# Start-up reordering: split query-weight load, separate bias semaphores, explicit first-layernorm slots for the first three chunks

A Trainium2 kernel in raw Bass, reviewed for correctness before it was run.

## The reference

~~~python
import numpy as np
import jax
import jax.numpy as jnp
def _softmax(x, axis=-1):
    return jax.nn.softmax(x, axis=axis)
def _gelu(x):
    return jax.nn.gelu(x, approximate=True)
def _silu(x):
    return jax.nn.silu(x)
def _sigmoid(x):
    return jax.nn.sigmoid(x)
def _layernorm(x, axis=-1, eps=1e-05):
    m = jnp.mean(x, axis=axis, keepdims=True)
    v = jnp.var(x, axis=axis, keepdims=True)
    return (x - m) / jnp.sqrt(v + eps)
def _scatter_add(tgt, idx, src, axis=0):
    return tgt.at[idx].add(src)
def _segment_sum(src, seg, n):
    return jax.ops.segment_sum(src, seg, n)
kernel_name = 'mk_xattn_ffn_d1_seqx_r2_6088c4'
def setup_inputs(seed: int=0):
    np.random.seed(seed)
    _w = jnp.asarray
    def _rec_inputs():
        import jax
        import jax.numpy as jnp
        _rk = jax.random.key(seed)
        x = -0.0002928 + 1 * jax.random.normal(jax.random.fold_in(_rk, 1), (2, 2048, 512), jnp.float32)
        _lenS = 2048 - jax.random.randint(jax.random.fold_in(_rk, 7), (2,), 0, max(1, 2048 // 4) + 1, jnp.int32)
        _lenS2 = 128 - jax.random.randint(jax.random.fold_in(_rk, 8), (2,), 0, max(1, 128 // 4) + 1, jnp.int32)
        _ctx_1024P = jax.random.normal(jax.random.fold_in(_rk, 11), (2, 16, 512), jnp.float32)
        _ctx_1024c = jax.random.dirichlet(jax.random.fold_in(_rk, 511), 0.3 * jnp.ones((16,), jnp.float32), (2, 128))
        _ctx_1024t = jnp.einsum('bsk,bkd->bsd', _ctx_1024c, _ctx_1024P)
        _ctx_1024t = _ctx_1024t * jax.lax.rsqrt(jnp.mean(jnp.square(_ctx_1024t)) + 1e-12) * 0.953939
        ctx_1024 = -1.39393e-06 + 0.999914 * (_ctx_1024t + 0.3 * jax.random.normal(jax.random.fold_in(_rk, 611), (2, 128, 512), jnp.float32))
        _validS = jnp.arange(2048)[None, :] < _lenS[:, None]
        _validS2 = jnp.arange(128)[None, :] < _lenS2[:, None]
        _causal = jnp.tril(jnp.ones((2048, 2048), dtype=bool))
        mask_Bx1xSxS2_fk0 = jnp.where(jnp.broadcast_to(_validS2[:, None, None, :], (2, 1, 2048, 128)), 0.0, 1.0).astype(jnp.float32)
        return (x, ctx_1024, mask_Bx1xSxS2_fk0)
    x, ctx_1024, mask_Bx1xSxS2_fk0 = _rec_inputs()
    def _L0_xattn_setup():
        import jax, jax.numpy as jnp
        import numpy as np
        MODEL_SIZE = 512
        H = 16
        KEY_SIZE = MODEL_SIZE // H
        key = jax.random.key(seed)
        ks = jax.random.split(key, 12)
        B, Q, K, D = (2, 1024, 1024, MODEL_SIZE)
        s = 1.0 / np.sqrt(D)
        inp = {'decoder_output': jax.random.normal(ks[0], (B, Q, D), jnp.float32), 'encoder_output': jax.random.normal(ks[1], (B, K, D), jnp.float32), 'mask': jax.random.randint(ks[2], (B, 1, Q, K), 0, 2).astype(jnp.float32), 'wq_w': jax.random.normal(ks[3], (D, D), jnp.float32) * s, 'wq_b': jnp.zeros((D,), jnp.float32), 'wk_w': jax.random.normal(ks[4], (D, D), jnp.float32) * s, 'wk_b': jnp.zeros((D,), jnp.float32), 'wv_w': jax.random.normal(ks[5], (D, D), jnp.float32) * s, 'wv_b': jnp.zeros((D,), jnp.float32), 'wo_w': jax.random.normal(ks[6], (D, D), jnp.float32) * s, 'wo_b': jnp.zeros((D,), jnp.float32)}
        return inp
    _L0_xattn_all = _L0_xattn_setup()
    _L0_xattn_in = {k: v for k, v in _L0_xattn_all.items() if k in ('wq_w', 'wq_b', 'wk_w', 'wk_b', 'wv_w', 'wv_b', 'wo_w', 'wo_b')}
    del _L0_xattn_all
    def _L0_ffn_setup():
        import jax, jax.numpy as jnp
        import numpy as np
        B, N, D = (4, 1024, 512)
        SPARSITY = 0.01
        key = jax.random.key(seed)
        k1, k2, k3 = jax.random.split(key, 3)
        x = jax.random.normal(k1, (B, N, D), dtype=jnp.float32)
        spatial = jax.random.normal(k2, (D, D), dtype=jnp.float32) * 0.02
        freq = jnp.fft.fft(spatial, axis=-1)
        k = int(D * SPARSITY)
        mag = jnp.abs(freq)
        kth = jax.lax.top_k(mag, k)[0][:, -1:]
        w_sparse = jnp.where(mag >= kth, freq, 0.0 + 0j)
        bias = jax.random.normal(k3, (D,), dtype=jnp.float32) * 0.01
        return {'x': x, 'w_freq_real': jnp.real(w_sparse).astype(jnp.float32), 'w_freq_imag': jnp.imag(w_sparse).astype(jnp.float32), 'bias': bias}
    _L0_ffn_all = _L0_ffn_setup()
    _L0_ffn_in = {k: v for k, v in _L0_ffn_all.items() if k in ('w_freq_real', 'w_freq_imag', 'bias')}
    del _L0_ffn_all
    return {'x': x, 'ctx_1024': ctx_1024, 'mask_Bx1xSxS2_fk0': mask_Bx1xSxS2_fk0, 'L0_xattn_wq_w': _L0_xattn_in['wq_w'], 'L0_xattn_wq_b': _L0_xattn_in['wq_b'], 'L0_xattn_wk_w': _L0_xattn_in['wk_w'], 'L0_xattn_wk_b': _L0_xattn_in['wk_b'], 'L0_xattn_wv_w': _L0_xattn_in['wv_w'], 'L0_xattn_wv_b': _L0_xattn_in['wv_b'], 'L0_xattn_wo_w': _L0_xattn_in['wo_w'], 'L0_xattn_wo_b': _L0_xattn_in['wo_b'], 'L0_ffn_w_freq_real': _L0_ffn_in['w_freq_real'], 'L0_ffn_w_freq_imag': _L0_ffn_in['w_freq_imag'], 'L0_ffn_bias': _L0_ffn_in['bias']}
def reference(x, ctx_1024, mask_Bx1xSxS2_fk0, L0_xattn_wq_w, L0_xattn_wq_b, L0_xattn_wk_w, L0_xattn_wk_b, L0_xattn_wv_w, L0_xattn_wv_b, L0_xattn_wo_w, L0_xattn_wo_b, L0_ffn_w_freq_real, L0_ffn_w_freq_imag, L0_ffn_bias):
    import jax
    import jax.numpy as jnp
    def _L0_xattn_ref(decoder_output, encoder_output, mask, wq_w, wq_b, wk_w, wk_b, wv_w, wv_b, wo_w, wo_b):
        import jax, jax.numpy as jnp
        import numpy as np
        MODEL_SIZE = 512
        H = 16
        KEY_SIZE = MODEL_SIZE // H
        B, Qs, D = decoder_output.shape
        Ks = encoder_output.shape[1]
        q = decoder_output @ wq_w + wq_b
        k = encoder_output @ wk_w + wk_b
        v = encoder_output @ wv_w + wv_b
        q = q.reshape(B, Qs, H, KEY_SIZE).transpose(0, 2, 1, 3)
        k = k.reshape(B, Ks, H, KEY_SIZE).transpose(0, 2, 1, 3)
        v = v.reshape(B, Ks, H, KEY_SIZE).transpose(0, 2, 1, 3)
        score = jnp.einsum('bhqd,bhkd->bhqk', q, k) / jnp.sqrt(jnp.asarray(KEY_SIZE, (score_dtype := q.dtype)))
        score = score * mask
        score = jnp.where(score == 0, jnp.asarray(-1000000000.0, score_dtype), score)
        alignment = jax.nn.softmax(score, axis=-1)
        context = jnp.einsum('bhqk,bhkd->bhqd', alignment, v)
        context = context.transpose(0, 2, 1, 3).reshape(B, Qs, D)
        return context @ wo_w + wo_b
    def _L0_ffn_ref(x, w_freq_real, w_freq_imag, bias):
        import jax, jax.numpy as jnp
        import numpy as np
        B, N, D = (4, 1024, 512)
        SPARSITY = 0.01
        w = jax.lax.complex(w_freq_real, w_freq_imag)
        x_freq = jnp.fft.fft(x, axis=-1)
        y_freq = jnp.einsum('bnd,do->bno', x_freq, w)
        y = jnp.real(jnp.fft.ifft(y_freq, axis=-1))
        return y + bias
    x = x + _L0_xattn_ref(_layernorm(x, axis=-1), ctx_1024, mask_Bx1xSxS2_fk0, L0_xattn_wq_w, L0_xattn_wq_b, L0_xattn_wk_w, L0_xattn_wk_b, L0_xattn_wv_w, L0_xattn_wv_b, L0_xattn_wo_w, L0_xattn_wo_b)
    x = x + _L0_ffn_ref(_layernorm(x, axis=-1), L0_ffn_w_freq_real, L0_ffn_w_freq_imag, L0_ffn_bias)
    return x
_drawn_inputs = setup_inputs
def setup_inputs(seed=0):
    import zlib
    import numpy as np
    out = dict(_drawn_inputs(seed))
    spreads = {'L0_xattn_wq_b': (0.0, 0.439),
     'L0_xattn_wk_b': (0.0, 0.8),
     'L0_xattn_wv_b': (0.0, 0.1),
     'L0_xattn_wo_b': (0.0, 0.1)}
    factors = {'L0_ffn_bias': 8.0}
    for name, (base, spread) in spreads.items():
        noise = np.random.default_rng([zlib.crc32(name.encode()), seed]).standard_normal(out[name].shape)
        drawn = base * np.exp(spread * noise) if base else spread * noise
        out[name] = jnp.asarray(drawn.astype(out[name].dtype))
    for name, factor in factors.items():
        out[name] = (out[name] * factor).astype(out[name].dtype)
    return out
~~~

## The kernel before

This version passed the check below.

~~~python
from contextlib import ExitStack
import concourse.bass as bass
from concourse import mybir
ALU = mybir.AluOpType
ACT = mybir.ActivationFunctionType
AX = mybir.AxisListType
F32 = mybir.dt.float32
F32R = mybir.dt.float32r
F16 = mybir.dt.float16
D = 512
NB = 2
S = 2048
KEYS = 128
CH = 256
NC = NB * S // CH
NS = 4 * NC
V0, V1 = -13, NS + 15
NEG = 1e9
MASK_SCALE = 1e-9 / 32.0 ** 0.5
EPS = 1e-5
NX = 6
NM = 3
NZ = 3
NO = 4
def plan():
    fills, slots, held = [], {}, []
    early = {
        -10: [("CT", 0), ("CT", 1)],
        -9: [("K", 0)],
        -8: [("K", 1)],
        -4: [("V", 0)], -3: [("V", 1)],
        0: [("U", 0)], 1: [("U", 1)], 2: [("U", 2), ("U", 3)],
        3: [("M", 0)], 4: [("M", 1)], 5: [("M", 2)], 6: [("M", 3)],
    }
    for v in range(V0, V1):
        c, r = divmod(v, 4)
        g = {
            0: [("Q", c + 1, 1), ("WO", c - 2, 0), ("XT", c + 2, 0)],
            1: [("XT", c + 2, 1), ("WO", c - 2, 1)],
            2: [("T2", c - 2, 0), ("Q", c + 2, 0), ("FF", c - 3, 1)],
            3: [("T2", c - 2, 1), ("FF", c - 2, 0)],
        }[r]
        g = [f for f in g if 0 <= f[1] < NC] + early.get(v, [])
        base = len(fills)
        fills += g
        gs = [("G", base + i) for i in range(len(g))]
        if g and g[0][0] in ("U", "M"):
            gs = [None] + gs
        items = [i for i in gs[:1] if i]
        if 0 <= v - 2 < NS:
            items += [("PT", v - 2, 0), ("PT", v - 2, 1)]
        items += gs[1:2]
        if 0 <= v + 1 < NS:
            items += [("S", v + 1, 0), ("S", v + 1, 1)]
        if 0 <= v - 3 < NS:
            items += [("PV", v - 3)]
        items += gs[2:]
        here = [base + i for i in range(len(g))]
        late = here[-1:] if g and g[-1][0] in ("XT", "FF") else []
        here = here[:len(here) - len(late)]
        now = 0 if g and g[0][0] in ("U", "M") else 1
        slots[v] = (items, held, here[:now], here[now:])
        held = late
    return fills, slots
def build(nc, x, ctx_in, mask, wq, bq, wk, bk, wv, bv, wo, bo, lparts, tables, bf, eye, out):
    fills, slots = plan()
    at = {f: n for n, f in enumerate(fills)}
    with ExitStack() as stack:
        def sem(name):
            return stack.enter_context(nc.semaphore(name))
        base = 16512
        top = nc.sbuf_usable_end
        stack.enter_context(nc.sbuf_tensor("arena", [128, (top - base) // 4 - 16], F32))
        pos = [base]
        def sb(name, shape, dt, where=None):
            n = 2 if dt == F16 else 4
            for s in shape[1:]:
                n *= s
            n = (n + 31) // 32 * 32
            a = pos[0] if where is None else where
            if where is None:
                pos[0] += n
            assert a + n <= top, (name, a + n, top)
            return nc.alloc_sbuf_tensor_at(name, shape, dt, offset=a), a
        xs, _ = sb("xs", [128, NX, 2, D], F32)
        xn, _ = sb("xn", [128, 2, D], F32)
        xth, _ = sb("xth", [128, 4, CH], F32R)
        xtl, _ = sb("xtl", [128, 4, CH], F32R)
        wqh, _ = sb("wqh", [128, 4, D], F32R)
        wql, _ = sb("wql", [128, 4, D], F32R)
        woh, _ = sb("woh", [128, 4, D], F32R)
        wol, _ = sb("wol", [128, 4, D], F32R)
        mh, _ = sb("mh", [128, 4, D], F32R)
        ml, _ = sb("ml", [128, 4, D], F32R)
        qh, _ = sb("qh", [128, 4, CH], F16)
        ql, _ = sb("ql", [128, 4, CH], F16)
        qs0, _ = sb("qs0", [128, 4, 4, CH], F16)
        qs1, a_qs1 = sb("qs1", [128, 4, 4, CH], F16)
        qs = [qs0, qs1]
        ks, _ = sb("ks", [128, 4, 4, NB, KEYS], F16)
        vs, _ = sb("vs", [128, NB, D], F32)
        ones, _ = sb("ones", [128, 128], F32)
        ident, _ = sb("ident", [128, 128], F32)
        ms, _ = sb("ms", [128, NM, 2, KEYS], F32)
        zs, a_zs = sb("zs", [128, NZ, 2, 4, KEYS], F32)
        pt, a_pt = sb("pt", [128, 2, 4, CH], F32)
        rec, _ = sb("rec", [128, 2, CH], F32)
        ch, a_ch = sb("ch", [128, 2, 4, CH], F32R)
        cl, _ = sb("cl", [128, 2, 4, CH], F32R)
        x1, _ = sb("x1", [128, NO, D], F32)
        x1n, _ = sb("x1n", [128, 2, D], F32)
        rzb, _ = sb("rzb", [128, 2, 8, 32], F32)
        cn, _ = sb("cn", [128, 2, CH], F32)
        x1h, a_x1h = sb("x1h", [128, 2, 4, 128], F32R)
        x1l, _ = sb("x1l", [128, 2, 4, 128], F32R)
        bob, _ = sb("bob", [128, D], F32)
        bfb, _ = sb("bfb", [128, D], F32)
        bqc, _ = sb("bqc", [128, 4], F32)
        bkc, _ = sb("bkc", [128, 4], F32)
        bvr, _ = sb("bvr", [1, D], F32)
        half, _ = sb("half", [128, 2], F32)
        st1, _ = sb("st1", [128, 2, 6], F32)
        ag1, _ = sb("ag1", [128, 2, 2, 2], F32)
        sm1, _ = sb("sm1", [128, 2, 3, 2], F32)
        st2, _ = sb("st2", [128, 2, 6], F32)
        ag2, _ = sb("ag2", [128, 2, 2], F32)
        sm2, _ = sb("sm2", [128, 2, 4], F32)
        nmin, _ = sb("nmin", [128, 4, 8], F32)
        nbias, _ = sb("nbias", [128, 4, 8], F32)
        zsum, _ = sb("zsum", [128, 4, 8], F32)
        rz, _ = sb("rz", [128, 4, 8], F32)
        us, a_us = sb("us", [128, 4, D], F32)
        wvs, a_wv = sb("wvs", [128, 4, D], F32)
        wks, _ = sb("wks", [128, 4, D], F32, a_zs)
        cxs, _ = sb("cxs", [128, NB, D], F32, a_zs + 8192)
        cxt, _ = sb("cxt", [128, NB, 4, KEYS], F32, a_pt)
        kh, _ = sb("kh", [128, 4, NB, KEYS], F16, a_qs1)
        kl, _ = sb("kl", [128, 4, NB, KEYS], F16, a_qs1 + 2048)
        lp, _ = sb("lp", [128, 16, 512], F32, a_ch)
        assert a_ch + 32768 == a_x1h
        tb, _ = sb("tb", [128, 4, D], F32, a_x1h)
        wqs, _ = sb("wqs", [128, 4, D], F32, a_us)
        wos, _ = sb("wos", [128, 4, D], F32, a_wv)
        bank = [stack.enter_context(nc.psum_tensor(f"bank{i}", [128, 512], F32)) for i in range(8)]
        A, PB, CX, G = bank[0:2], bank[2:4], bank[4], bank[5:8]
        d_x = [sem(f"d_x{i}") for i in range(NX)]
        d_m = [sem(f"d_m{i}") for i in range(NM)]
        d_q = [sem(f"d_q{i}") for i in range(2)]
        d_o = [sem(f"d_o{i}") for i in range(NO)]
        d_eye, d_cx, d_wq, d_wk, d_wv, d_wo = (sem(f"d_{n}") for n in ("eye", "cx", "wq", "wk", "wv", "wo"))
        d_b, d_tb, d_ks = (sem(f"d_{n}") for n in ("b", "tb", "ks"))
        d_lp = [sem(f"d_lp{i}") for i in range(4)]
        g_done, sc_done, pt_done, pv_done = (sem(n) for n in ("g_done", "sc_done", "pt_done", "pv_done"))
        g_hi, ex_done, pt_copied, ch_done = (sem(n) for n in ("g_hi", "ex_done", "pt_copied", "ch_done"))
        w_hi, rc_done = sem("w_hi"), sem("rc_done")
        g_free, tt_done, eq_done, mn_done = (sem(n) for n in ("g_free", "tt_done", "eq_done", "mn_done"))
        rz_done, cn_done, s1_done, a1_done, s2_done, a2_done, w_lo = (
            sem(n) for n in ("rz_done", "cn_done", "s1_done", "a1_done", "s2_done", "a2_done", "w_lo"))
        p_const, p_ms, p_nb, p_cl, p_n1, p_xb, p_n2, p_x1b, p_sm, p_l, p_rz = (
            sem(n) for n in ("p_const", "p_ms", "p_nb", "p_cl", "p_n1", "p_xb", "p_n2", "p_x1b", "p_sm", "p_l", "p_rz"))
        hi_count = {}
        for n, f in enumerate(fills):
            if f[0] in ("XT", "Q", "T2", "M", "K"):
                hi_count[n] = len(hi_count) + 1
        def tile_of(c, t):
            return 2 * c + t
        x_d = x.rearrange("b (c t p) d -> p (b c) t d", t=2, p=128)
        m_d = mask.rearrange("b o (c t p) k -> p (b o c) t k", t=2, p=128)
        o_d = out.rearrange("b (n p) d -> p (b n) d", p=128)
        def w_view(w):
            return w.rearrange("(k p) n -> p k n", p=128)
        block = stack.enter_context(nc.Block())
        @block.sync
        def _(sp):
            def load_x(c):
                if c >= NX:
                    sp.wait_ge(g_free, at["WO", c - NX, 1] + 1)
                sp.dma_start(xs[:, c % NX], x_d[:, c]).then_inc(d_x[c % NX], 16)
            def load_mask(c):
                if c >= NM:
                    sp.wait_ge(tt_done, 2 * (4 * (c - NM) + 3) + 2)
                sp.dma_start(ms[:, c % NM], m_d[:, c]).then_inc(d_m[c % NM], 16)
            def stack_q(c):
                sp.wait_ge(g_free, at["Q", c, 1] + 1)
                if c == 1:
                    sp.wait_ge(d_ks, 12 * 16)
                if c >= 2:
                    sp.wait_ge(sc_done, 2 * (4 * (c - 2) + 3) + 2)
                for j in range(4):
                    for k, src in enumerate((qh, ql, qh)):
                        sp.dma_start(qs[c % 2][32 * k:32 * k + 32, :, j, :],
                                     src[32 * j:32 * j + 32, :, :]).then_inc(d_q[c % 2], 16)
            def store(c, t):
                n = tile_of(c, t)
                sp.wait_ge(g_free, at["FF", c, t] + 1)
                sp.dma_start(o_d[:, n], x1[:, n % NO, :]).then_inc(d_o[n % NO], 16)
            def load_parts(i):
                sp.dma_start(lp[:, 4 * i:4 * i + 4, :], lparts[:, 4 * i:4 * i + 4, :]).then_inc(d_lp[i], 16)
            sp.dma_start(cxs[:], ctx_in.rearrange("b k d -> k b d")).then_inc(d_cx, 16)
            sp.dma_start(ident[:], eye).then_inc(d_eye, 16)
            sp.dma_start(wks[:], w_view(wk)).then_inc(d_wk, 16)
            load_x(0)
            sp.dma_start(bqc[:], bq).then_inc(d_b, 16)
            sp.dma_start(bkc[:], bk).then_inc(d_b, 16)
            sp.dma_start(bvr[:], bv.rearrange("(o n) -> o n", o=1)).then_inc(d_b, 16)
            sp.dma_start(bob[:], bo.rearrange("(o n) -> o n", o=1).broadcast_to([128, D])).then_inc(d_b, 16)
            sp.dma_start(bfb[:], bf.rearrange("(o n) -> o n", o=1).broadcast_to([128, D])).then_inc(d_b, 16)
            sp.dma_start(wqs[:], w_view(wq)).then_inc(d_wq, 16)
            load_x(1)
            sp.dma_start(wvs[:], w_view(wv)).then_inc(d_wv, 16)
            load_mask(0)
            load_x(2)
            sp.wait_ge(g_free, at["K", 1] + 1)
            for j in range(4):
                for k, src in enumerate((kh, kh, kl)):
                    sp.dma_start(ks[32 * k:32 * k + 32, :, j, :, :].rearrange("p g b k -> p g (b k)"),
                                 src[32 * j:32 * j + 32].rearrange("p g b k -> p g (b k)")).then_inc(d_ks, 16)
            for i in range(2):
                load_parts(i)
            for v in range(V0, V1):
                c, r = divmod(v, 4)
                if r == 1 and 0 <= c + 1 < NC:
                    stack_q(c + 1)
                if v == -3:
                    sp.dma_start(tb[:], tables).then_inc(d_tb, 16)
                if v == 0:
                    sp.wait_ge(g_done, at["V", 1] + 1)
                    sp.dma_start(wos[:], w_view(wo)).then_inc(d_wo, 16)
                if r == 2 and 3 <= c + 4 < NC:
                    load_x(c + 4)
                if v == -2:
                    load_parts(2)
                    load_parts(3)
                if r == 0 and 1 <= c + 1 < NC:
                    load_mask(c + 1)
                if r == 0 and 0 <= c - 3 < NC:
                    store(c - 3, 0)
                if r == 3 and 0 <= c - 3 < NC:
                    store(c - 3, 1)
            for i in range(NO):
                sp.wait_ge(d_o[i], 16 * len(range(i, 2 * NC, NO)))
        @block.tensor
        def _(pe):
            def split_mm(o, pairs):
                mm = []
                for (h, l), (m, n) in pairs:
                    mm += [(h, m), (h, n), (l, m)]
                for i, (a, b) in enumerate(mm):
                    last = pe.matmul(o, a, b, start=(i == 0), stop=(i == len(mm) - 1))
                return last
            def full_mm(o, pairs):
                for i, (a, b) in enumerate(pairs):
                    last = pe.matmul(o, a, b, start=(i == 0), stop=(i == len(pairs) - 1))
                return last
            def fill(n):
                kind, c, *rest = fills[n]
                f = rest[0] if rest else 0
                o = G[n % 3]
                if n >= 3:
                    pe.wait_ge(g_free, n - 2)
                if kind == "CT":
                    if c == 0:
                        pe.wait_ge(d_eye, 16)
                        pe.wait_ge(d_cx, 16)
                    for k in range(4):
                        last = pe.transpose(o[:, 128 * k:128 * k + 128], cxs[:, c, 128 * k:128 * k + 128], ident[:])
                elif kind == "K":
                    pe.wait_ge(d_wk, 16)
                    pe.wait_ge(g_free, at["CT", 1] + 1)
                    for i in range(2):
                        g = 2 * c + i
                        last = full_mm(o[:, 256 * i:256 * i + 256],
                                       [(wks[:, k, 128 * g:128 * g + 128], cxt[:, :, k, :]) for k in range(4)])
                elif kind == "V":
                    pe.wait_ge(d_wv, 16)
                    pe.wait_ge(d_b, 5 * 16)
                    pe.wait_ge(p_const, 1)
                    last = full_mm(o[:], [(cxt[:, c, k, :], wvs[:, k, :]) for k in range(4)]
                                   + [(ones[0:1, :], bvr[:])])
                elif kind == "U":
                    pe.wait_ge(p_l, 6 if c < 2 else 12)
                    pe.wait_ge(d_tb, 16)
                    u, dt = divmod(c, 2)
                    pairs = []
                    for part in range(2):
                        for k in range(2):
                            lhs = lp[:, 4 * (2 * u + part), 256 * k + 128 * dt:256 * k + 128 * dt + 128]
                            pairs.append((lhs, tb[:, 2 * part + k, :]))
                    last = full_mm(o[:], pairs)
                elif kind == "M":
                    pe.wait_ge(g_free, at["U", 3] + 1)
                    last = full_mm(o[:], [(us[:, k, 128 * c:128 * c + 128], tb[:, k, :]) for k in range(4)])
                elif kind == "XT":
                    pe.wait_ge(p_n1, 2 * c + 2)
                    for i in range(2):
                        for t in range(2):
                            a = 256 * i + 128 * t
                            k = 2 * f + i
                            last = pe.transpose(o[:, a:a + 128], xn[:, t, 128 * k:128 * k + 128], ident[:])
                elif kind == "Q":
                    pe.wait_ge(w_lo, 1)
                    pe.wait_ge(g_free, at["XT", c, 1] + 1)
                    for i in range(2):
                        g = slice(128 * (2 * f + i), 128 * (2 * f + i) + 128)
                        last = split_mm(o[:, 256 * i:256 * i + 256],
                                        [((wqh[:, k, g], wql[:, k, g]), (xth[:, k, :], xtl[:, k, :]))
                                         for k in range(4)])
                elif kind == "WO":
                    pe.wait_ge(w_lo, 3)
                    pe.wait_ge(ch_done, 4 * c + 4)
                    pe.wait_ge(p_cl, 4 * c + 4)
                    g = slice(128 * f, 128 * f + 128)
                    last = split_mm(o[:], [((ch[:, c % 2, k, g], cl[:, c % 2, k, g]), (woh[:, k, :], wol[:, k, :]))
                                           for k in range(4)])
                elif kind == "T2":
                    pe.wait_ge(p_n2, tile_of(c, f) + 1)
                    for k in range(4):
                        last = pe.transpose(o[:, 128 * k:128 * k + 128], x1n[:, f, 128 * k:128 * k + 128], ident[:])
                elif kind == "FF":
                    pe.wait_ge(g_free, max(at["T2", c, f], at["M", 3]) + 1)
                    last = split_mm(o[:], [((x1h[:, f, k, :], x1l[:, f, k, :]), (mh[:, k, :], ml[:, k, :]))
                                           for k in range(4)])
                last.then_inc(g_done, 1)
            def scores(s, t):
                n = 2 * s + t
                c, g = divmod(s, 4)
                if s == 0:
                    pe.wait_ge(d_ks, 12 * 16)
                if g == 0:
                    pe.wait_ge(d_q[c % 2], 12 * 16 * (c // 2 + 1))
                if n >= 2:
                    pe.wait_ge(tt_done, n - 1)
                for j in range(4):
                    last = pe.matmul(A[n % 2][:, 128 * j:128 * j + 128], qs[c % 2][0:96, g, j, 128 * t:128 * t + 128],
                                     ks[0:96, g, j, c // (NC // NB), :], start=True, stop=True)
                last.then_inc(sc_done, 1)
            def turn(s, f):
                n = 2 * s + f
                pe.wait_ge(ex_done, s + 1)
                if n >= 2:
                    pe.wait_ge(pt_copied, n - 1)
                for i in range(2):
                    for t in range(2):
                        a = 256 * i + 128 * t
                        last = pe.transpose(PB[f][:, a:a + 128], zs[:, s % NZ, t, 2 * f + i, :], ident[:])
                last.then_inc(pt_done, 1)
            def weigh(s):
                c, g = divmod(s, 4)
                b = c // (NC // NB)
                pe.wait_ge(pt_copied, 2 * s + 2)
                if s >= 1:
                    pe.wait_ge(cn_done, s)
                else:
                    pe.wait_ge(g_free, at["V", 1] + 1)
                pe.wait_ge(p_rz, s + 1)
                for t in range(2):
                    pe.transpose(CX[:, 256 + 128 * t:384 + 128 * t],
                                 rzb[:, s % 2, 4 * t:4 * t + 4, :], ident[:])
                for j in range(4):
                    h = 32 * (4 * g + j)
                    last = pe.matmul(CX[32 * j:32 * j + 32, 0:256], vs[:, b, h:h + 32],
                                     pt[:, s % 2, j, :], start=True, stop=True)
                last.then_inc(pv_done, 1)
            for v in range(V0, V1):
                for item in slots[v][0]:
                    if item[0] == "S":
                        scores(*item[1:])
                    elif item[0] == "G":
                        fill(item[1])
                    elif item[0] == "PT":
                        turn(*item[1:])
                    else:
                        weigh(item[1])
        @block.scalar
        def _(act):
            def hi(n):
                if n not in hi_count:
                    return
                kind, c, *rest = fills[n]
                f = rest[0] if rest else 0
                src = G[n % 3]
                act.wait_ge(g_done, n + 1)
                if kind == "XT":
                    last = act.copy(xth[:, 2 * f:2 * f + 2, :], src[:])
                elif kind == "T2":
                    last = act.copy(x1h[:, f, :, :], src[:])
                elif kind == "M":
                    last = act.copy(mh[:, c, :], src[:])
                elif kind == "K":
                    if c == 0:
                        act.wait_ge(d_b, 5 * 16)
                    for i in range(2):
                        g = 2 * c + i
                        last = act.activation(kh[:, g], src[:, 256 * i:256 * i + 256].rearrange(
                            "p (b k) -> p b k", b=NB), ACT.Identity, bias=bkc[:, g:g + 1])
                elif kind == "Q":
                    if f == 0 and c >= 1:
                        act.wait_ge(d_q[(c - 1) % 2], 12 * 16 * ((c - 1) // 2 + 1))
                    for i in range(2):
                        g = 2 * f + i
                        last = act.activation(qh[:, g, :], src[:, 256 * i:256 * i + 256], ACT.Identity,
                                              bias=bqc[:, g:g + 1])
                last.then_inc(g_hi, 1)
            def exps(s, t):
                if t == 0:
                    act.wait_ge(p_nb, s + 1)
                for j in range(4):
                    z = zs[:, s % NZ, t, j, :]
                    i = 4 * t + j
                    last = act.activation(z, z, ACT.Exp, bias=nbias[:, s % 4, i:i + 1], scale=-NEG,
                                          accum_out=zsum[:, s % 4, i:i + 1])
                if t == 1:
                    last.then_inc(ex_done, 1)
            def copy_pt(s, f):
                act.wait_ge(pt_done, 2 * s + f + 1)
                if f == 0 and s >= 2:
                    act.wait_ge(pv_done, s - 1)
                act.copy(pt[:, s % 2, 2 * f:2 * f + 2, :], PB[f][:]).then_inc(pt_copied, 1)
            def copy_rec(s):
                act.wait_ge(pv_done, s + 1)
                act.copy(rec[:, s % 2, :], CX[:, 256:512]).then_inc(rc_done, 1)
            def ctx_hi(s):
                c, g = divmod(s, 4)
                act.wait_ge(cn_done, s + 1)
                if g == 0 and c >= 2:
                    act.wait_ge(g_done, at["WO", c - 2, 1] + 1)
                act.copy(ch[:, c % 2, g, :], cn[:, s % 2, :]).then_inc(ch_done, 1)
            for v in range(V0, V1):
                held, first, rest = slots[v][1:]
                if v == -7:
                    act.wait_ge(d_wq, 16)
                    act.copy(wqh[:], wqs[:]).then_inc(w_hi, 1)
                if v == 4:
                    act.wait_ge(d_wo, 16)
                    act.copy(woh[:], wos[:]).then_inc(w_hi, 1)
                if 0 <= v - 4 < NS:
                    copy_rec(v - 4)
                for n in held:
                    hi(n)
                if 0 <= v - 1 < NS:
                    exps(v - 1, 0)
                for n in first:
                    hi(n)
                if 0 <= v - 2 < NS:
                    copy_pt(v - 2, 0)
                    copy_pt(v - 2, 1)
                if 0 <= v - 1 < NS:
                    exps(v - 1, 1)
                if 0 <= v - 4 < NS:
                    ctx_hi(v - 4)
                for n in rest:
                    hi(n)
        @block.vector
        def _(dve):
            def lo(n):
                kind, c, *rest = fills[n]
                f = rest[0] if rest else 0
                src = G[n % 3]
                if n in hi_count:
                    dve.wait_ge(g_hi, hi_count[n])
                else:
                    dve.wait_ge(g_done, n + 1)
                if kind == "CT":
                    last = dve.tensor_copy(cxt[:, c], src[:].rearrange("p (k n) -> p k n", k=4))
                elif kind == "V":
                    last = dve.tensor_copy(vs[:, c, :], src[:])
                elif kind == "U":
                    last = dve.tensor_scalar(us[:, c, :], src[:], 1.0 / D, None, ALU.mult)
                elif kind == "M":
                    last = dve.tensor_tensor(ml[:, c, :], src[:], mh[:, c, :].bitcast(F32), ALU.subtract)
                elif kind == "XT":
                    last = dve.tensor_tensor(xtl[:, 2 * f:2 * f + 2, :],
                                             src[:].rearrange("p (k n) -> p k n", k=2),
                                             xth[:, 2 * f:2 * f + 2, :].bitcast(F32), ALU.subtract)
                elif kind == "T2":
                    last = dve.tensor_tensor(x1l[:, f, :, :], src[:].rearrange("p (k n) -> p k n", k=4),
                                             x1h[:, f, :, :].bitcast(F32), ALU.subtract)
                elif kind == "K":
                    for i in range(2):
                        g = 2 * c + i
                        last = dve.scalar_tensor_tensor(
                            out=kl[:, g], in0=src[:, 256 * i:256 * i + 256].rearrange("p (b k) -> p b k", b=NB),
                            scalar=bkc[:, g:g + 1], in1=kh[:, g], op0=ALU.add, op1=ALU.subtract)
                elif kind == "Q":
                    for i in range(2):
                        g = 2 * f + i
                        last = dve.scalar_tensor_tensor(
                            out=ql[:, g, :], in0=src[:, 256 * i:256 * i + 256], scalar=bqc[:, g:g + 1],
                            in1=qh[:, g, :], op0=ALU.add, op1=ALU.subtract)
                elif kind == "WO":
                    n1 = tile_of(c, f)
                    dve.wait_ge(p_xb, n1 + 1)
                    if n1 >= NO:
                        dve.wait_ge(d_o[n1 % NO], 16 * (n1 // NO))
                    last = dve.tensor_tensor(x1[:, n1 % NO, :], src[:], xs[:, c % NX, f, :], ALU.add)
                elif kind == "FF":
                    n1 = tile_of(c, f)
                    dve.wait_ge(p_x1b, n1 + 1)
                    last = dve.tensor_tensor(x1[:, n1 % NO, :], src[:], x1[:, n1 % NO, :], ALU.add)
                last.then_inc(g_free, 1)
            def mask_mul(s, t):
                n = 2 * s + t
                c = s // 4
                dve.wait_ge(sc_done, n + 1)
                dve.wait_ge(p_ms, c + 1)
                if t == 0 and s >= NZ:
                    dve.wait_ge(pt_done, 2 * (s - NZ) + 2)
                dve.tensor_tensor(zs[:, s % NZ, t], A[n % 2][:].rearrange("p (h k) -> p h k", h=4),
                                  ms[:, c % NM, t, :].unsqueeze(1).broadcast_to([128, 4, KEYS]),
                                  ALU.mult).then_inc(tt_done, 1)
            def zero_to_neg(s):
                z = zs[:, s % NZ].rearrange("p t h k -> p (t h k)")
                dve.wait_ge(tt_done, 2 * s + 2)
                dve.scalar_tensor_tensor(out=z, in0=z, scalar=0.0, in1=z, op0=ALU.is_equal,
                                         op1=ALU.subtract).then_inc(eq_done, 1)
            def least(s):
                dve.wait_ge(eq_done, s + 1)
                dve.tensor_reduce(nmin[:, s % 4, :], zs[:, s % NZ].rearrange("p t h k -> p (t h) k"),
                                  AX.X, ALU.min).then_inc(mn_done, 1)
            def recip(s):
                dve.wait_ge(ex_done, s + 1)
                dve.reciprocal(rz[:, s % 4, :], zsum[:, s % 4, :]).then_inc(rz_done, 1)
            def ctx_norm(s):
                dve.wait_ge(rc_done, s + 1)
                if s >= 2:
                    dve.wait_ge(p_cl, s - 1)
                dve.tensor_tensor(cn[:, s % 2, :], CX[:, 0:256], rec[:, s % 2, :], ALU.mult).then_inc(cn_done, 1)
            def stats1(c, t):
                n = tile_of(c, t)
                if t == 0:
                    dve.wait_ge(d_x[c % NX], 16 * (c // NX + 1))
                    if c >= 2:
                        dve.wait_ge(p_n1, 2 * (c - 2) + 2)
                dve.bn_stats(st1[:, t, :], xs[:, c % NX, t, :]).then_inc(s1_done, 1)
            def mean1(c, t):
                n = tile_of(c, t)
                dve.wait_ge(s1_done, n + 1)
                dve.bn_aggr(ag1[:, c % 2, t, :], st1[:, t, :]).then_inc(a1_done, 1)
            def stats2(c, t):
                n = tile_of(c, t)
                dve.wait_ge(g_free, at["WO", c, t] + 1)
                if n >= 2:
                    dve.wait_ge(p_n2, n - 1)
                dve.bn_stats(st2[:, t, :], x1[:, n % NO, :]).then_inc(s2_done, 1)
            def mean2(c, t):
                n = tile_of(c, t)
                dve.wait_ge(s2_done, n + 1)
                dve.bn_aggr(ag2[:, t, :], st2[:, t, :]).then_inc(a2_done, 1)
            for v in range(V0, V1):
                c, r = divmod(v, 4)
                held, first, rest = slots[v][1:]
                if v == -7:
                    dve.wait_ge(w_hi, 1)
                    dve.tensor_tensor(wql[:], wqs[:], wqh[:].bitcast(F32), ALU.subtract).then_inc(w_lo, 1)
                if 0 <= v < NS:
                    mask_mul(v, 0)
                    mask_mul(v, 1)
                for n in held:
                    lo(n)
                if 0 <= v < NS:
                    zero_to_neg(v)
                if 0 <= v - 4 < NS:
                    ctx_norm(v - 4)
                for n in first:
                    lo(n)
                if 0 <= v < NS:
                    least(v)
                for n in rest:
                    lo(n)
                tasks = []
                if r == 3 and 0 <= c + 4 < NC:
                    tasks.append((stats1, mean1, c + 4, 0))
                if r == 2 and 0 <= c + 3 < NC:
                    tasks.append((stats1, mean1, c + 3, 1))
                if r == 0 and 0 <= c - 2 < NC:
                    tasks.append((stats2, mean2, c - 2, 0))
                if r == 1 and 0 <= c - 2 < NC:
                    tasks.append((stats2, mean2, c - 2, 1))
                for stats, _, *ct in tasks:
                    stats(*ct)
                if 0 <= v - 2 < NS:
                    recip(v - 2)
                for _, mean, *ct in tasks:
                    mean(*ct)
                if v in (6, 7):
                    k = slice(2 * (v - 6), 2 * (v - 6) + 2)
                    dve.wait_ge(w_hi, 2)
                    dve.tensor_tensor(wol[:, k], wos[:, k], woh[:, k].bitcast(F32), ALU.subtract).then_inc(w_lo, 1)
        @block.gpsimd
        def _(pool):
            small = [0]
            def step(ins):
                small[0] += 1
                ins.then_inc(p_sm, 1)
                pool.wait_ge(p_sm, small[0])
            def norm1(c):
                pool.wait_ge(a1_done, 2 * c + 2)
                a, m = ag1[:, c % 2], sm1[:, c % 2]
                step(pool.tensor_scalar(m[:, 0, :], a[:, :, 1], EPS, None, ALU.add))
                step(pool.tensor_tensor(m[:, 1, :], m[:, 0, :], half[:], ALU.pow))
                step(pool.tensor_scalar(m[:, 2, :], a[:, :, 0], -1.0, None, ALU.mult))
                if c >= 1:
                    pool.wait_ge(g_done, at["XT", c - 1, 1] + 1)
                for t in range(2):
                    pool.tensor_scalar(xn[:, t, :], xs[:, c % NX, t, :], m[:, 2, t:t + 1], m[:, 1, t:t + 1],
                                       ALU.add, ALU.mult).then_inc(p_n1, 1)
            def add_bo(c, t):
                if c == 0 and t == 0:
                    pool.wait_ge(d_b, 5 * 16)
                pool.wait_ge(p_n1, 2 * c + t + 1)
                z = xs[:, c % NX, t, :]
                pool.tensor_tensor(z, z, bob[:], ALU.add).then_inc(p_xb, 1)
            def norm2(c, t):
                n = tile_of(c, t)
                pool.wait_ge(a2_done, n + 1)
                m = sm2[:, t]
                step(pool.tensor_scalar(m[:, 0:1], ag2[:, t, 1:2], EPS, None, ALU.add))
                step(pool.tensor_tensor(m[:, 1:2], m[:, 0:1], half[:, 0:1], ALU.pow))
                step(pool.tensor_scalar(m[:, 2:3], ag2[:, t, 0:1], -1.0, None, ALU.mult))
                if n >= 2:
                    pool.wait_ge(g_done, at["T2", c - 1, t] + 1)
                z = x1[:, n % NO, :]
                pool.tensor_scalar(x1n[:, t, :], z, m[:, 2:3], m[:, 1:2], ALU.add, ALU.mult).then_inc(p_n2, 1)
                pool.wait_ge(p_n2, n + 1)
                pool.tensor_tensor(z, z, bfb[:], ALU.add).then_inc(p_x1b, 1)
            def scale_mask(c):
                pool.wait_ge(d_m[c % NM], 16 * (c // NM + 1))
                z = ms[:, c % NM]
                pool.tensor_scalar(z, z, MASK_SCALE, None, ALU.mult).then_inc(p_ms, 1)
            def bias(s):
                pool.wait_ge(mn_done, s + 1)
                if s >= 4:
                    pool.wait_ge(ex_done, s - 3)
                pool.tensor_scalar(nbias[:, s % 4, :], nmin[:, s % 4, :], NEG, None, ALU.mult).then_inc(p_nb, 1)
            def spread(s):
                pool.wait_ge(rz_done, s + 1)
                if s >= 2:
                    pool.wait_ge(pv_done, s - 1)
                pool.tensor_copy(rzb[:, s % 2], rz[:, s % 4, :].unsqueeze(2).broadcast_to([128, 8, 32])).then_inc(p_rz, 1)
            def ctx_lo(s):
                c, g = divmod(s, 4)
                pool.wait_ge(ch_done, s + 1)
                pool.tensor_tensor(cl[:, c % 2, g, :], cn[:, s % 2, :], ch[:, c % 2, g, :].bitcast(F32),
                                   ALU.subtract).then_inc(p_cl, 1)
            def fold(q):
                o1, o2 = ((ALU.add, ALU.add), (ALU.subtract, ALU.add),
                          (ALU.add, ALU.subtract), (ALU.subtract, ALU.subtract))[q]
                pool.wait_ge(d_lp[q], 16)
                for i, (a, b, o) in enumerate(((0, 1, o1), (2, 3, o1), (0, 2, o2))):
                    if i == 2:
                        pool.wait_ge(p_l, 3 * q + 2)
                    a, b = 4 * q + a, 4 * q + b
                    pool.tensor_tensor(lp[:, a, :], lp[:, a, :], lp[:, b, :], o).then_inc(p_l, 1)
            pool.memset(ones[:], 1.0).then_inc(p_const, 1)
            pool.memset(half[:], -0.5).then_inc(p_const, 1)
            pool.wait_ge(p_const, 2)
            for v in range(V0, V1):
                c, r = divmod(v, 4)
                if 0 <= v - 3 < NS:
                    spread(v - 3)
                if r == 1 and 0 <= c - 2 < NC:
                    norm2(c - 2, 0)
                if r == 2 and 0 <= c - 2 < NC:
                    norm2(c - 2, 1)
                if r == 3 and 0 <= c + 3 < NC:
                    norm1(c + 3)
                if 0 <= v < NS:
                    bias(v)
                if 0 <= v - 4 < NS:
                    ctx_lo(v - 4)
                if r == 2 and 0 <= c + 1 < NC:
                    scale_mask(c + 1)
                if r == 3 and 0 <= c + 3 < NC:
                    add_bo(c + 3, 0)
                if r == 0 and 0 <= c + 2 < NC:
                    add_bo(c + 2, 1)
                for q in {-3: [0], -2: [1], 0: [2], 1: [3]}.get(v, []):
                    fold(q)
def host_layout(wr, wi):
    import numpy as np
    n = D // 2
    k = np.arange(n)
    p, q = k, (D - k) % D
    z = np.zeros((n, n), wr.dtype)
    def four(m):
        return [m[np.ix_(p, p)].copy(), m[np.ix_(q, p)].copy(), m[np.ix_(p, q)].copy(), m[np.ix_(q, q)].copy()]
    l1 = four(wr)
    a, b, c, d = four(wi)
    a[0], b[0], c[0], d[0] = wr[n, p], z[0], wr[n, q], z[0]
    l2 = [a, b, c, d]
    c, d, a, b = four(wi)
    a[:, 0], b[:, 0], c[:, 0], d[:, 0] = wr[p, n], wr[q, n], z[0], z[0]
    l3 = [a, b, c, d]
    a, b, c, d = four(wr)
    a[0], b[0], c[0], d[0] = wi[n, q], wi[n, p], z[0], z[0]
    a[:, 0], b[:, 0], c[:, 0], d[:, 0] = wi[p, n], wi[q, n], z[0], z[0]
    a[0, 0], b[0, 0] = wr[n, n], z[0, 0]
    l4 = [a, b, c, d]
    parts = np.stack([m.reshape(2, 128, n).transpose(1, 0, 2).reshape(128, 2 * n) for m in l1 + l2 + l3 + l4], 1)
    return np.ascontiguousarray(parts)
def dft_tables():
    import numpy as np
    n = D // 2
    kj = np.outer(np.arange(n), np.arange(D)) % D
    c, s = np.cos(2 * np.pi * kj / D), np.sin(2 * np.pi * kj / D)
    c[0] = 0.5
    s[0] = 1.0 - 2.0 * (np.arange(D) % 2)
    t = np.concatenate([c, s]).astype(np.float32).reshape(4, 128, D).transpose(1, 0, 2)
    return np.ascontiguousarray(t)
def kernel(x, ctx_1024, mask_Bx1xSxS2_fk0, L0_xattn_wq_w, L0_xattn_wq_b, L0_xattn_wk_w, L0_xattn_wk_b,
           L0_xattn_wv_w, L0_xattn_wv_b, L0_xattn_wo_w, L0_xattn_wo_b, L0_ffn_w_freq_real,
           L0_ffn_w_freq_imag, L0_ffn_bias):
    import numpy as np
    import concourse.bacc as bacc
    from concourse.bass_utils import run_bass_kernel_spmd
    nc = bacc.Bacc("TRN2", target_bir_lowering=False, num_devices=1)
    arrays = {
        "in_x": x, "in_ctx": ctx_1024, "in_mask": mask_Bx1xSxS2_fk0,
        "in_wq": L0_xattn_wq_w, "in_bq": L0_xattn_wq_b, "in_wk": L0_xattn_wk_w, "in_bk": L0_xattn_wk_b,
        "in_wv": L0_xattn_wv_w, "in_bv": L0_xattn_wv_b, "in_wo": L0_xattn_wo_w, "in_bo": L0_xattn_wo_b,
        "in_lparts": host_layout(np.asarray(L0_ffn_w_freq_real), np.asarray(L0_ffn_w_freq_imag)),
        "in_tables": dft_tables(), "in_bf": L0_ffn_bias, "in_eye": np.eye(128, dtype=np.float32),
    }
    for n in ("in_bq", "in_bk"):
        arrays[n] = np.asarray(arrays[n]).reshape(4, 128).T
    arrays = {n: np.ascontiguousarray(a) for n, a in arrays.items()}
    args = [nc.dram_tensor(n, a.shape, mybir.dt.from_np(a.dtype), kind="ExternalInput").ap()
            for n, a in arrays.items()]
    args.append(nc.dram_tensor("out_0", (NB, S, D), F32, kind="ExternalOutput").ap())
    build(nc, *args)
    r = run_bass_kernel_spmd(nc, [arrays], core_ids=[0])
    return r.results[0]["out_0"]
~~~

## The change

The change shortens the prologue of the fused attention and FFN kernel. The query weight arrives in two halves with a semaphore each, so that ScalarE and VectorE can split the first half into high and low parts while the second half is still loading. The two broadcast bias rows move behind more urgent loads and get their own semaphore. The layernorm statistics and normalisation of chunks 0 to 2 take explicit slots through `stats_slot` and `norm_slot`, while later chunks keep their old slots.

~~~diff
--- before.py
+++ after.py
@@ -61,8 +61,12 @@
         now = 0 if g and g[0][0] in ("U", "M") else 1
         slots[v] = (items, held, here[:now], here[now:])
         held = late
     return fills, slots
+def stats_slot(c, t):
+    return (-12, -7, -3)[c] if c < 3 else 4 * (c - 4) + 3 if t == 0 else 4 * (c - 3) + 2
+def norm_slot(c):
+    return (-9, -7, -2)[c] if c < 3 else 4 * (c - 3) + 3
 def build(nc, x, ctx_in, mask, wq, bq, wk, bk, wv, bv, wo, bo, lparts, tables, bf, eye, out):
     fills, slots = plan()
     at = {f: n for n, f in enumerate(fills)}
     with ExitStack() as stack:
@@ -146,9 +150,10 @@
         d_x = [sem(f"d_x{i}") for i in range(NX)]
         d_m = [sem(f"d_m{i}") for i in range(NM)]
         d_q = [sem(f"d_q{i}") for i in range(2)]
         d_o = [sem(f"d_o{i}") for i in range(NO)]
-        d_eye, d_cx, d_wq, d_wk, d_wv, d_wo = (sem(f"d_{n}") for n in ("eye", "cx", "wq", "wk", "wv", "wo"))
+        d_eye, d_cx, d_wk, d_wv, d_wo, d_bb = (sem(f"d_{n}") for n in ("eye", "cx", "wk", "wv", "wo", "bb"))
+        d_wq = [sem(f"d_wq{i}") for i in range(2)]
         d_b, d_tb, d_ks = (sem(f"d_{n}") for n in ("b", "tb", "ks"))
         d_lp = [sem(f"d_lp{i}") for i in range(4)]
         g_done, sc_done, pt_done, pv_done = (sem(n) for n in ("g_done", "sc_done", "pt_done", "pv_done"))
         g_hi, ex_done, pt_copied, ch_done = (sem(n) for n in ("g_hi", "ex_done", "pt_copied", "ch_done"))
@@ -202,12 +207,13 @@
             load_x(0)
             sp.dma_start(bqc[:], bq).then_inc(d_b, 16)
             sp.dma_start(bkc[:], bk).then_inc(d_b, 16)
             sp.dma_start(bvr[:], bv.rearrange("(o n) -> o n", o=1)).then_inc(d_b, 16)
-            sp.dma_start(bob[:], bo.rearrange("(o n) -> o n", o=1).broadcast_to([128, D])).then_inc(d_b, 16)
-            sp.dma_start(bfb[:], bf.rearrange("(o n) -> o n", o=1).broadcast_to([128, D])).then_inc(d_b, 16)
-            sp.dma_start(wqs[:], w_view(wq)).then_inc(d_wq, 16)
+            for i in range(2):
+                sp.dma_start(wqs[:, 2 * i:2 * i + 2], w_view(wq)[:, 2 * i:2 * i + 2]).then_inc(d_wq[i], 16)
             load_x(1)
+            sp.dma_start(bob[:], bo.rearrange("(o n) -> o n", o=1).broadcast_to([128, D])).then_inc(d_bb, 16)
+            sp.dma_start(bfb[:], bf.rearrange("(o n) -> o n", o=1).broadcast_to([128, D])).then_inc(d_bb, 16)
             sp.dma_start(wvs[:], w_view(wv)).then_inc(d_wv, 16)
             load_mask(0)
             load_x(2)
             sp.wait_ge(g_free, at["K", 1] + 1)
@@ -272,9 +278,9 @@
                         last = full_mm(o[:, 256 * i:256 * i + 256],
                                        [(wks[:, k, 128 * g:128 * g + 128], cxt[:, :, k, :]) for k in range(4)])
                 elif kind == "V":
                     pe.wait_ge(d_wv, 16)
-                    pe.wait_ge(d_b, 5 * 16)
+                    pe.wait_ge(d_b, 3 * 16)
                     pe.wait_ge(p_const, 1)
                     last = full_mm(o[:], [(cxt[:, c, k, :], wvs[:, k, :]) for k in range(4)]
                                    + [(ones[0:1, :], bvr[:])])
                 elif kind == "U":
@@ -297,17 +303,17 @@
                             a = 256 * i + 128 * t
                             k = 2 * f + i
                             last = pe.transpose(o[:, a:a + 128], xn[:, t, 128 * k:128 * k + 128], ident[:])
                 elif kind == "Q":
-                    pe.wait_ge(w_lo, 1)
+                    pe.wait_ge(w_lo, 2)
                     pe.wait_ge(g_free, at["XT", c, 1] + 1)
                     for i in range(2):
                         g = slice(128 * (2 * f + i), 128 * (2 * f + i) + 128)
                         last = split_mm(o[:, 256 * i:256 * i + 256],
                                         [((wqh[:, k, g], wql[:, k, g]), (xth[:, k, :], xtl[:, k, :]))
                                          for k in range(4)])
                 elif kind == "WO":
-                    pe.wait_ge(w_lo, 3)
+                    pe.wait_ge(w_lo, 4)
                     pe.wait_ge(ch_done, 4 * c + 4)
                     pe.wait_ge(p_cl, 4 * c + 4)
                     g = slice(128 * f, 128 * f + 128)
                     last = split_mm(o[:], [((ch[:, c % 2, k, g], cl[:, c % 2, k, g]), (woh[:, k, :], wol[:, k, :]))
@@ -387,9 +393,9 @@
                 elif kind == "M":
                     last = act.copy(mh[:, c, :], src[:])
                 elif kind == "K":
                     if c == 0:
-                        act.wait_ge(d_b, 5 * 16)
+                        act.wait_ge(d_b, 3 * 16)
                     for i in range(2):
                         g = 2 * c + i
                         last = act.activation(kh[:, g], src[:, 256 * i:256 * i + 256].rearrange(
                             "p (b k) -> p b k", b=NB), ACT.Identity, bias=bkc[:, g:g + 1])
@@ -427,10 +433,12 @@
                 act.copy(ch[:, c % 2, g, :], cn[:, s % 2, :]).then_inc(ch_done, 1)
             for v in range(V0, V1):
                 held, first, rest = slots[v][1:]
                 if v == -7:
-                    act.wait_ge(d_wq, 16)
-                    act.copy(wqh[:], wqs[:]).then_inc(w_hi, 1)
+                    for i in range(2):
+                        k = slice(2 * i, 2 * i + 2)
+                        act.wait_ge(d_wq[i], 16)
+                        act.copy(wqh[:, k], wqs[:, k]).then_inc(w_hi, 1)
                 if v == 4:
                     act.wait_ge(d_wo, 16)
                     act.copy(woh[:], wos[:]).then_inc(w_hi, 1)
                 if 0 <= v - 4 < NS:
@@ -530,8 +538,10 @@
                 if t == 0:
                     dve.wait_ge(d_x[c % NX], 16 * (c // NX + 1))
                     if c >= 2:
                         dve.wait_ge(p_n1, 2 * (c - 2) + 2)
+                if n >= 2:
+                    dve.wait_ge(a1_done, n - 1)
                 dve.bn_stats(st1[:, t, :], xs[:, c % NX, t, :]).then_inc(s1_done, 1)
             def mean1(c, t):
                 n = tile_of(c, t)
                 dve.wait_ge(s1_done, n + 1)
@@ -549,10 +559,12 @@
             for v in range(V0, V1):
                 c, r = divmod(v, 4)
                 held, first, rest = slots[v][1:]
                 if v == -7:
-                    dve.wait_ge(w_hi, 1)
-                    dve.tensor_tensor(wql[:], wqs[:], wqh[:].bitcast(F32), ALU.subtract).then_inc(w_lo, 1)
+                    for i in range(2):
+                        k = slice(2 * i, 2 * i + 2)
+                        dve.wait_ge(w_hi, i + 1)
+                        dve.tensor_tensor(wql[:, k], wqs[:, k], wqh[:, k].bitcast(F32), ALU.subtract).then_inc(w_lo, 1)
                 if 0 <= v < NS:
                     mask_mul(v, 0)
                     mask_mul(v, 1)
                 for n in held:
@@ -567,12 +579,9 @@
                     least(v)
                 for n in rest:
                     lo(n)
                 tasks = []
-                if r == 3 and 0 <= c + 4 < NC:
-                    tasks.append((stats1, mean1, c + 4, 0))
-                if r == 2 and 0 <= c + 3 < NC:
-                    tasks.append((stats1, mean1, c + 3, 1))
+                tasks += [(stats1, mean1, a, t) for a in range(NC) for t in range(2) if stats_slot(a, t) == v]
                 if r == 0 and 0 <= c - 2 < NC:
                     tasks.append((stats2, mean2, c - 2, 0))
                 if r == 1 and 0 <= c - 2 < NC:
                     tasks.append((stats2, mean2, c - 2, 1))
@@ -583,9 +592,9 @@
                 for _, mean, *ct in tasks:
                     mean(*ct)
                 if v in (6, 7):
                     k = slice(2 * (v - 6), 2 * (v - 6) + 2)
-                    dve.wait_ge(w_hi, 2)
+                    dve.wait_ge(w_hi, 3)
                     dve.tensor_tensor(wol[:, k], wos[:, k], woh[:, k].bitcast(F32), ALU.subtract).then_inc(w_lo, 1)
         @block.gpsimd
         def _(pool):
             small = [0]
@@ -605,9 +614,9 @@
                     pool.tensor_scalar(xn[:, t, :], xs[:, c % NX, t, :], m[:, 2, t:t + 1], m[:, 1, t:t + 1],
                                        ALU.add, ALU.mult).then_inc(p_n1, 1)
             def add_bo(c, t):
                 if c == 0 and t == 0:
-                    pool.wait_ge(d_b, 5 * 16)
+                    pool.wait_ge(d_bb, 2 * 16)
                 pool.wait_ge(p_n1, 2 * c + t + 1)
                 z = xs[:, c % NX, t, :]
                 pool.tensor_tensor(z, z, bob[:], ALU.add).then_inc(p_xb, 1)
             def norm2(c, t):
@@ -661,10 +670,11 @@
                 if r == 1 and 0 <= c - 2 < NC:
                     norm2(c - 2, 0)
                 if r == 2 and 0 <= c - 2 < NC:
                     norm2(c - 2, 1)
-                if r == 3 and 0 <= c + 3 < NC:
-                    norm1(c + 3)
+                for a in range(NC):
+                    if norm_slot(a) == v:
+                        norm1(a)
                 if 0 <= v < NS:
                     bias(v)
                 if 0 <= v - 4 < NS:
                     ctx_lo(v - 4)
~~~

## The check

The check is the build for the chip, then a run in the instruction-level simulator with its race detector on. The run must end, and the outputs must be finite and agree with the reference within bounds. The ways it can end:

A. it passes
B. a data race: two accesses to the same memory (SBUF, PSUM or DRAM) that nothing orders, a PSUM bank conflict among them
C. a semaphore race: a wait that different increments can meet, or an increment or clear that is not ordered with a wait and can change what the wait sees
D. deadlock or hang: instructions wait on each other for ever, whether the build finds the cycle, the simulator stops, or the run times out
E. NaN or inf turns up in an output or on the way
F. wrong values: finite, but they differ from the reference by more than the check allows
G. a read of memory that was never written or still holds another tile's data, or an access out of bounds
H. the build refuses the kernel: no space, an operand or instruction that the hardware rules do not allow, or a check of the builder such as low-precision accumulation
I. the chip stops the program with an error

## The review, before the run

**Slot functions.** For c >= 3, `stats_slot` gives 4(c-4)+3 and 4(c-3)+2, and `norm_slot` gives 4(c-3)+3. These equal the old `r == 3` and `r == 2` conditions up to c = 15 (v = 47, 50 and 51). For c < 3, both tiles run at -12, -7 and -3, and the norms run at -9, -7 and -2. Every slot is at or above V0 = -13. Tile order stays monotone: tiles 0,1 at -12; 2,3 at -7; 4,5 at -3; 6 at -1; 7 at 2; 8 at 3. The counts `s1_done >= n + 1` and `a1_done >= 2 * c + 2` therefore keep their meaning.

**`st1`, two slots by t.** Two stats now run before two means, in different slots. Reuse two tiles later is covered by `dve.wait_ge(a1_done, n - 1)`. For n = 2 it needs 1 and for n = 3 it needs 2, and both came at v = -12. The wait names only earlier VectorE work, so it cannot block on itself.

**`ag1` and `sm1`, two slots by c.** `stats1(2,0)` waits for `p_n1 >= 2`, so `norm1(0)` has finished with slot 0. `stats1(3,0)` waits for 4. `norm1(c)` follows through `a1_done`, which also orders its `sm1` writes after the reads of chunk c-2.

**`xn`, single buffer, now rewritten earlier.** This place deserves the least trust. The fill numbers are CT 0,1; K0 2; XT(0,0) 3; K1 4; XT(0,1) 5; Q(0,0) 6; Q(0,1) 7; XT(1,0) 8; V0 9; XT(1,1) 10.
- `norm1(1)` at v = -7 waits for `g_done >= 6`. Fill 5 needs `p_n1 >= 2`, given by GpSimd at -9, and `g_free >= 3`, given by VectorE at -9.
- `norm1(2)` at v = -2 waits for `g_done >= 11`. Fill 10 needs `p_n1 >= 4` and `g_free >= 8`, where VectorE frees fill 7 at v = -4.
- Neither wait depends on later GpSimd work such as `fold` or `scale_mask`, so no cycle forms.

**VectorE blocking at -7.** It waits for `w_hi` 1 and 2, which ScalarE gives at the start of its own slot -7 after `d_wq[i]`. It then waits for `d_x[1]`. SP issues all of these loads before its first wait. At -3 `d_x[2]` is likewise already issued. At -1 `d_x[3]` comes from SP slot -2, behind `g_free >= 8`, which is already met.

**Weight counts.** `w_hi` goes 1, 2 for `wqh` and 3 for `woh`; the `wol` wait is now 3. `w_lo` goes 1, 2 for `wql` and 3, 4 for `wol`; Q waits for 2 and WO for 4. The `wqh` and `wqs` visibility follows transitively. `us` reuses the `wqs` bytes only in the U fills, behind PE's Q waits and VectorE's own `w_hi >= 2`.

**DMA semaphores.** `d_b` now has three loads and every waiter uses 48. `d_bb` has two, and its waiter uses 32. Each `d_wq[i]` has one. All waits are for full totals, which the Trainium skill's "DMA: Bandwidth & Descriptors" calls for, since intermediate values do not say which bytes have landed. `bqc`, `bkc` and `bvr` stay under `d_b`. `bob` and `bfb` are read only on GpSimd, after `add_bo(0,0)` has waited.

**`xs` in place.** `add_bo` still waits for `p_n1`, which follows `a1_done`, so statistics and normalisation have read the raw values. The `p_xb` order is unchanged.

**Weaker transitive edges.** `a1_done >= 6` now implies VectorE progress only through -3 instead of -2. GpSimd's writes around there (`xn`, `xs`, `ms`, `lp`) have their own direct waits. The `lp` aliases are first reused at v >= 3, as before.

**Shapes and names.** `wqs[:, 2 * i:2 * i + 2]`, `w_view(wq)[:, ...]` and `wqh[:, k].bitcast(F32)` follow forms already used in the kernel. No old use of the scalar `d_wq` remains. Arithmetic, dtypes and PSUM use are unchanged.

Chances: A 93%, B 2.5%, C 1%, D 1.5%, E 0.3%, F 0.5%, G 0.4%, H 0.7%, I 0.1%.

Forecast: A

## The result

The version passed the check.

## An earlier try

An earlier version of this change failed with a data race:

~~~text
RaceCondition: Single-core race (core 0)
WRITE(st1_85) without proper synchronization with prior op READ(st1_85) which is DVE instruction #29, but this WRITE is only synchronized with DVE instructions through #28.
Prior Instruction I-6290 : DVE BNStatsAggregate wait:S[s1_done]>=5 out=[dt.float32@ag1_86_set:[[8, 128], [1, 2]]] in=[dt.float32@st1_85_set:[[12, 128], [1, 6]]]  update:S[a1_done]++1
Current Instruction I-6298 : DVE BNStats wait:S[p_n1]>=4 out=[dt.float32@st1_85_set:[[12, 128], [1, 6]]] in=[dt.float32@xs_49_set+3072:[[6144, 128], [1, 512]]]  update:S[s1_done]++1
~~~

From that version to this one:

~~~diff
--- before.py
+++ after.py
@@ -539,6 +539,8 @@
                     dve.wait_ge(d_x[c % NX], 16 * (c // NX + 1))
                     if c >= 2:
                         dve.wait_ge(p_n1, 2 * (c - 2) + 2)
+                if n >= 2:
+                    dve.wait_ge(a1_done, n - 1)
                 dve.bn_stats(st1[:, t, :], xs[:, c % NX, t, :]).then_inc(s1_done, 1)
             def mean1(c, t):
                 n = tile_of(c, t)
~~~

## Which parts matter

Each of these was run through the same check:

- the change without its part at lines 301 to 391 (from `pe.wait_ge(w_lo, 1)`) of the kernel before: deadlocked ("DeadlockException: Deadlock detected! / simulate(): machine quiescent with 27 timeline(s) still parked — deadlock: /   core 0 I-125: parked on SemWait { wait: SyncWait { sync_type: semaphore, id: 140, ant_name: Some("g_free"), wait_mode: sem_ge_imm, wait_value: Some(5), wait_reg: None }, receive_overhead_ns: 0 }")

## Why

**`st1`, decided by the earlier try.** The buffer has one slot per t, so tile n shares its slot with tile n - 2. In the race report the WRITE waits for `p_n1 >= 4`. From `dve.wait_ge(p_n1, 2 * (c - 2) + 2)` that is c = 3, t = 0, tile 6. The prior READ waits for `s1_done >= 5`, which is n + 1 with n = 4, that is `mean1(2, 0)`.

Slot -3 issues stats 4, stats 5, mean 4, mean 5 on VectorE. `mean1` for tile 5 waits for `s1_done >= 6`, which stats 5 sets. Stats 5 stands in front of mean 4, so that wait does not prove that mean 4 has finished reading. The report says the same: ordered "through #28" while the reader is #29.

The fill at slot -2 does not help either. It is fill 12, `Q(1,0)`; PE starts it after `g_free` 11, which VectorE reached within slot -3 before its stats. `p_n1 >= 4` only goes back to the means of tiles 2 and 3.

In the kernel before, stats (2,0) and mean (2,0) ran at -5, and stats (2,1) ran at -2. `mean1(2, 1)`'s wait for `s1_done >= 6` then followed mean (2,0), so the reuse was ordered without anyone naming it. Putting both tiles of a chunk in one slot removed that edge. The two lines

`if n >= 2:`
`dve.wait_ge(a1_done, n - 1)`

restore it: for n = 6 the wait is 5, which includes mean 4. The diff to the passing version is these two lines alone, so they decide it.

**`d_b`, shown by the run without lines 301 to 391.** That part holds three edits: the Q wait on `w_lo`, the WO wait on `w_lo`, and ScalarE's wait on `d_b`. With it left out, ScalarE still waits for 5 * 16 = 80, while `d_b` now gets three loads, 48.

ScalarE's first fill is K0 (fill 2) at slot -9, and it holds there for good. `g_hi` stays 0, so VectorE holds in `lo(2)` and `g_free` stays at 2 after CT 0 and 1. SP comes later, at `sp.wait_ge(g_free, at["K", 1] + 1)`. K1 is fill 4, so that is `g_free >= 5`, the wait in the message. PE's other wait for 5 belongs to fill 7, but PE stops at fill 5, which needs `g_free >= 3`. The parked wait is therefore SP's, and the holder is ScalarE.

**`w_lo` and `w_hi`.** The split raises `w_lo` to 2 for `wql` and 4 for `wol`, and `w_hi` to 2 and then 3. With Q still waiting for 1, that wait would not cover the second subtract, which writes `wql[:, 2:4]`; the order would rest on `pe.wait_ge(g_free, at["XT", c, 1] + 1)`, since VectorE frees fill 5 at slot -6, after both subtracts. WO with 3 has no such cover: the other waits in front of `WO(0, 0)` reach VectorE's slot 7 before its end, where the second `wol` subtract stands. Neither was run alone; in the run above PE stops before its first Q fill.

**`xn`, one buffer, earlier norms.** `norm1(c)` waits for `g_done` of `XT(c-1, 1)`: 6 for c = 1 and 11 for c = 2. Those fills' own waits are for `p_n1` of the previous chunk and earlier `g_free` counts, and the fills in front of them on PE add waits for loads, `w_lo` and `p_const` that need no later norm, so no cycle forms. The pass agrees; no run removed this wait.

**Not settled.** No run tested the separate `d_bb` count or the `wol` wait of 3 by itself, and nothing shown measures whether the prologue got shorter.

## On a chip

The pass rests on the simulator's order and its race detector; no run on a chip is shown. The Trainium skill's "VectorE: DVE Perf Modes" measures that a read after a write on the Vector engine is not safe without a semaphore, but it does not measure the write after a read that `st1` had, so whether the earlier version would have gone wrong on silicon is open.

## The review in hindsight

The forecast was right. The deciding step was "Reuse two tiles later is covered by `dve.wait_ge(a1_done, n - 1)`", together with the remark that two stats now run before two means: this is exactly the order that the earlier try lacked. The count "`d_b` now has three loads and every waiter uses 48" closed the place that the run with a part left out turned into a deadlock.

One real weakness is in the ranking. The review called `xn` the place of least trust, and worked `st1` only at n = 2 and n = 3. The earlier try raced at tile 6, where `p_n1 >= 4` looks like cover and is not. Working that trip would have shown why the wait is needed, rather than only that it is there.

## What to carry to other kernels

When instructions of one engine are regrouped, look for orderings that the old interleaving gave for free. As the race report counts it, a wait on a semaphore set by a later compute instruction also covers earlier compute instructions on that engine (DMA completions give no such cover), and batching two producers ahead of two consumers can remove that cover. Give each reused slot a wait on its own last reader. When loads move off a shared semaphore, recount every waiter on every engine, since one left at an old total that the loads no longer reach holds its engine for good.
